# Early weight-sum units: new holding buffers in xnT, GpSimd load, make and store order, and the ACT wait before the compacted columns are filled

A Trainium2 kernel in raw Bass, reviewed for correctness before it was run.

## The reference

~~~python
import numpy as np
import jax
import jax.numpy as jnp
def _softmax(x, axis=-1):
    return jax.nn.softmax(x, axis=axis)
def _gelu(x):
    return jax.nn.gelu(x, approximate=True)
def _silu(x):
    return jax.nn.silu(x)
def _sigmoid(x):
    return jax.nn.sigmoid(x)
def _layernorm(x, axis=-1, eps=1e-05):
    m = jnp.mean(x, axis=axis, keepdims=True)
    v = jnp.var(x, axis=axis, keepdims=True)
    return (x - m) / jnp.sqrt(v + eps)
def _scatter_add(tgt, idx, src, axis=0):
    return tgt.at[idx].add(src)
def _segment_sum(src, seg, n):
    return jax.ops.segment_sum(src, seg, n)
kernel_name = 'mk_recurrent_d1_jaxref_r2_9564ea'
def setup_inputs(seed: int=0):
    np.random.seed(seed)
    _w = jnp.asarray
    def _L0_attn_setup():
        import jax, jax.numpy as jnp
        import numpy as np
        D_MODEL = 1024
        N_HEADS = 16
        HEAD_DIM = D_MODEL // N_HEADS
        SCALE = HEAD_DIM ** (-0.5)
        key = jax.random.key(seed)
        ks = jax.random.split(key, 9)
        B, L, D = (4, 2048, D_MODEL)
        s = 1.0 / np.sqrt(D)
        inp = {'x': jax.random.normal(ks[0], (B, L, D), dtype=jnp.float32)}
        inp['Wq'] = jax.random.normal(ks[1], (D, D), dtype=jnp.float32) * s
        inp['bq'] = jnp.zeros((D,), dtype=jnp.float32)
        inp['Wk'] = jax.random.normal(ks[2], (D, D), dtype=jnp.float32) * s
        inp['bk'] = jnp.zeros((D,), dtype=jnp.float32)
        inp['Wv'] = jax.random.normal(ks[3], (D, D), dtype=jnp.float32) * s
        inp['bv'] = jnp.zeros((D,), dtype=jnp.float32)
        inp['Wo'] = jax.random.normal(ks[4], (D, D), dtype=jnp.float32) * s
        inp['bo'] = jnp.zeros((D,), dtype=jnp.float32)
        return inp
    _L0_attn_in = _L0_attn_setup()
    def _L0_ffn_setup():
        import jax, jax.numpy as jnp
        import numpy as np
        E = 8
        K = 2
        CAP = 256
        H = 1024
        F = 4096
        key = jax.random.key(seed)
        ks = jax.random.split(key, 6)
        inp = {'hidden_states': jax.random.normal(ks[0], (2, 512, H), jnp.float32), 'router_w': jax.random.normal(ks[1], (E, H), jnp.float32) * (0.01 / np.sqrt(H)), 'w1': jax.random.normal(ks[2], (F, H), jnp.float32) * (1.0 / np.sqrt(H)), 'b1': jax.random.normal(ks[3], (F,), jnp.float32) * 0.01, 'w2': jax.random.normal(ks[4], (H, F), jnp.float32) * (1.0 / np.sqrt(F)), 'b2': jax.random.normal(ks[5], (H,), jnp.float32) * 0.01}
        return inp
    _L0_ffn_in = _L0_ffn_setup()
    _d = {'L0_attn_x': _L0_attn_in['x'], 'L0_attn_Wq': _L0_attn_in['Wq'], 'L0_attn_bq': _L0_attn_in['bq'], 'L0_attn_Wk': _L0_attn_in['Wk'], 'L0_attn_bk': _L0_attn_in['bk'], 'L0_attn_Wv': _L0_attn_in['Wv'], 'L0_attn_bv': _L0_attn_in['bv'], 'L0_attn_Wo': _L0_attn_in['Wo'], 'L0_attn_bo': _L0_attn_in['bo'], 'L0_ffn_router_w': _L0_ffn_in['router_w'], 'L0_ffn_w1': _L0_ffn_in['w1'], 'L0_ffn_b1': _L0_ffn_in['b1'], 'L0_ffn_w2': _L0_ffn_in['w2'], 'L0_ffn_b2': _L0_ffn_in['b2']}
    _x0 = _d['L0_attn_x']
    _d['L0_attn_x'] = jax.random.normal(jax.random.fold_in(jax.random.key(seed), 1), (4, 1024, 1024), dtype=_x0.dtype)
    del _x0
    return _d
def reference(L0_attn_x, L0_attn_Wq, L0_attn_bq, L0_attn_Wk, L0_attn_bk, L0_attn_Wv, L0_attn_bv, L0_attn_Wo, L0_attn_bo, L0_ffn_router_w, L0_ffn_w1, L0_ffn_b1, L0_ffn_w2, L0_ffn_b2):
    def _L0_attn_ref(x, Wq, bq, Wk, bk, Wv, bv, Wo, bo):
        import jax, jax.numpy as jnp
        import numpy as np
        D_MODEL = 1024
        N_HEADS = 16
        HEAD_DIM = D_MODEL // N_HEADS
        SCALE = HEAD_DIM ** (-0.5)
        B, L, D = x.shape
        H, Hd = (N_HEADS, HEAD_DIM)
        q = jnp.einsum('bld,ed->ble', x, Wq) + bq
        k = jnp.einsum('bld,ed->ble', x, Wk) + bk
        v = jnp.einsum('bld,ed->ble', x, Wv) + bv
        phi_q = jax.nn.elu(q) + 1.0
        phi_k = jax.nn.elu(k) + 1.0
        phi_q = phi_q.reshape(B, L, H, Hd)
        phi_k = phi_k.reshape(B, L, H, Hd)
        v = v.reshape(B, L, H, Hd)
        kv_sum = jnp.cumsum(phi_k * v, axis=1)
        context = (phi_q * kv_sum).reshape(B, L, D) * SCALE
        return jnp.einsum('bld,ed->ble', context, Wo) + bo
    def _L0_ffn_ref(hidden_states, router_w, w1, b1, w2, b2):
        import jax, jax.numpy as jnp
        import numpy as np
        E = 8
        K = 2
        CAP = 256
        H = 1024
        F = 4096
        orig_shape = hidden_states.shape
        x = hidden_states.reshape(-1, H)
        N = x.shape[0]
        logits = x @ router_w.T
        probs = jax.nn.softmax(logits, axis=-1)
        top_p, top_i = jax.lax.top_k(probs, K)
        expert_flat = top_i.T.reshape(-1)
        probs_flat = top_p.T.reshape(-1)
        token_idx = jnp.tile(jnp.arange(N), K)
        onehot = (expert_flat[:, None] == jnp.arange(E)[None, :]).astype(jnp.int32)
        pos = jnp.take_along_axis(jnp.cumsum(onehot, axis=0), expert_flat[:, None], axis=1)[:, 0] - 1
        keep = pos < CAP
        dest = expert_flat * CAP + pos
        dest_m = jnp.where(keep, dest, E * CAP)
        buf = jnp.zeros((E * CAP, H), x.dtype).at[dest_m].set(x[token_idx], mode='drop')
        h = jax.nn.gelu(buf @ w1.T + b1, approximate=False) @ w2.T + b2
        gathered = jnp.where(keep[:, None], h[jnp.where(keep, dest, 0)], 0.0) * probs_flat[:, None]
        out = jnp.zeros_like(x).at[token_idx].add(gathered)
        return out.reshape(orig_shape)
    x = L0_attn_x
    xn = _layernorm(x, axis=-1)
    s = _L0_attn_ref(xn, L0_attn_Wq, L0_attn_bq, L0_attn_Wk, L0_attn_bk, L0_attn_Wv, L0_attn_bv, L0_attn_Wo, L0_attn_bo)
    g = _silu(_L0_ffn_ref(xn, L0_ffn_router_w, L0_ffn_w1, L0_ffn_b1, L0_ffn_w2, L0_ffn_b2))
    x = x + s * g
    return x
_drawn_inputs = setup_inputs
def setup_inputs(seed=0):
    import zlib
    import numpy as np
    out = dict(_drawn_inputs(seed))
    spreads = {'L0_attn_bq': (0.0, 0.432),
     'L0_attn_bk': (0.0, 0.333),
     'L0_attn_bv': (0.0, 0.1),
     'L0_attn_bo': (0.0, 2.0)}
    factors = {'L0_ffn_b1': 8.0, 'L0_ffn_b2': 8.0}
    for name, (base, spread) in spreads.items():
        noise = np.random.default_rng([zlib.crc32(name.encode()), seed]).standard_normal(out[name].shape)
        drawn = base * np.exp(spread * noise) if base else spread * noise
        out[name] = jnp.asarray(drawn.astype(out[name].dtype))
    for name, factor in factors.items():
        out[name] = (out[name] * factor).astype(out[name].dtype)
    return out
~~~

## The kernel before

This version passed the check below.

Parts that the change does not touch are left out, as marked.

~~~python
from contextlib import ExitStack
import numpy as np
import concourse.bass as bass
from concourse import mybir
F32 = mybir.dt.float32
F16 = mybir.dt.float16
I32 = mybir.dt.int32
U32 = mybir.dt.uint32
ALU = mybir.AluOpType
ACT = mybir.ActivationFunctionType
AX = mybir.AxisListType
ds = bass.ds
P = 128
TOKENS, D, F = 4096, 1024, 4096
SEQ = 1024
EXPERTS, TOPK, CAPACITY = 8, 2, 256
HEAD_DIM = 64
SCALE = HEAD_DIM ** -0.5
EPS = 1e-5
TILES = TOKENS // P
TOKEN_BLOCKS = TOKENS // 512
SEQ_TILES = SEQ // P
CH = D // P
SLOTS = EXPERTS * CAPACITY
SLOT_TILES = SLOTS // P
BLOCK = 512
BLOCKS = SLOTS // BLOCK
WIDE = SLOTS + P
GROUP = 32
NO_ROW = 8192
GF = 512
ATT_GROUPS, FFN_GROUPS = D // GF, F // GF
GROUPS = ATT_GROUPS + FFN_GROUPS
HALVES = 2
STEPS = HALVES * GROUPS
QUADS = 2 * STEPS
PAIRS = 4
HALF_TILES = SLOT_TILES // HALVES
XS, WS, KVS = 2.0 ** 5, 2.0 ** 8, 2.0 ** 4
WM, CS, HS = 2.0 ** 6, 1.0, 2.0 ** 2
HI, LO = 0, 1
PASSES = ((HI, HI), (HI, LO), (LO, HI))
UP = (1, 2, 6, 7, 5, 4, 3)
DOWN = (2, 1, 6, 5, 3, 7, 4)
A_OF = {1: "11", 2: "12", 3: "S4", 4: "22", 5: "S1", 6: "S2", 7: "S3"}
B_OF = {1: "11", 2: "21", 3: "22", 4: "T4", 5: "T1", 6: "T2", 7: "T3"}
A_NAMES = ("11", "12", "S2", "S1", "S4", "S3", "22")
UP_A = [A_OF[p] for p in UP]
DOWN_A = [A_OF[p] for p in DOWN]
C11, C12, C21, C22 = range(4)
DOWN_INTO = (C11, C11, C21, C22, C12, C22, C21)
DOWN_STARTS = (True, True, False, False, False, True, False)
# ... lines 53 to 65 left out
def build(nc, x, x_t, w_kv, router, w_up, w_down, b_k, b_v, b_q, b_o, b_1, b_2, out):
    kvs_dram = nc.dram_tensor("kvs_dram", (CH, P, WIDE), F32, kind="Internal").ap()
    s_dram = nc.dram_tensor("s_dram", (SLOT_TILES, P, D), F32, kind="Internal").ap()
    meta_dram = nc.dram_tensor("meta_dram", (SLOTS, 2), I32, kind="Internal").ap()
    xop_dram = nc.dram_tensor("xop_dram", (7, P, 2, 4, BLOCK), F16, kind="Internal").ap()
    xraw_dram = nc.dram_tensor("xraw_dram", (2, P, 2, 4, 2 * BLOCK), F16, kind="Internal").ap()
    up_dram = nc.dram_tensor("up_dram", (2 * GROUPS, 7, P, 2, BLOCK), F16, kind="Internal").ap()
    up_sums = nc.dram_tensor("up_sums", (2 * GROUPS, P, 4, BLOCK), F32, kind="Internal").ap()
    down_sums = nc.dram_tensor("down_sums", (GROUPS, P, 4, 2 * BLOCK), F32, kind="Internal").ap()
    down_dram = nc.dram_tensor("down_dram", (GROUPS, 7, P, 2, 2, BLOCK), F16, kind="Internal").ap()
    x_tiles = x.rearrange("(t p) d -> t p d", p=P)
    win_dram = kvs_dram.rearrange("c p s -> p c s")
    with ExitStack() as ctx:
        def sb(name, shape, dt):
            return ctx.enter_context(nc.sbuf_tensor(name, shape, dt))
        def sem(name):
            return ctx.enter_context(nc.semaphore(name))
        arena = sb("arena", [P, 33 * 1024], F32)
        xnT = sb("xnT", [P, 2, CH, WIDE], F16)
        wkv = arena[:, 0:16 * 1024].bitcast(F16).rearrange("p (q h e) -> p q h e", q=2 * CH, h=2)
        def part(at, n):
            at += 16
            return arena[:, at * 1024:at * 1024 + n * 1024]
        x_in = [part(u, 1) for u in range(2)]
        x_hl = [part(2 + u, 1).bitcast(F16).rearrange("p (h d) -> p h d", h=2) for u in range(2)]
        xT = [part(4 + u, 1).bitcast(F16).rearrange("p (h c t) -> p h c t", h=2, c=CH) for u in range(2)]
        k_raw, k_exp, v_raw = part(6, 1), part(7, 1), part(8, 1)
        kv_hl = part(9, 1).bitcast(F16).rearrange("p (h e) -> p h e", h=2)
        window = [part(10 + u, 1).rearrange("p (c s) -> p c s", c=CH) for u in range(2)]
        bk_row, bv_row = part(12, 1), part(13, 1)
        sum_ring = [part(n, 1).rearrange("p (b n) -> p b n", b=4) for n in (15, 14, 16)]
        acc = arena[:, 0:8192].rearrange("p (t c e) -> p t c e", t=PAIRS, c=4)
        t_stage = arena[:, 0:8192].bitcast(F16).rearrange("p (i h c s) -> p i h c s", i=4, h=2, c=4)
        US, DS = 4, 3
        spare = sb("spare", [P, BLOCK], F32)
        up_stage = [arena[:, 8192 + BLOCK * u:8192 + BLOCK * (u + 1)] for u in range(US - 1)] + [spare[:, :]]
        down_stage = [arena[:, 9728 + 2 * BLOCK * u:9728 + 2 * BLOCK * (u + 1)] for u in range(DS)]
        b_row = arena[:, 12800:12800 + D]
        up_blocks = arena[:, 13824:13824 + 5 * BLOCK].bitcast(F16).rearrange("p (j h n) -> p j h n", j=5, h=2)
        g_ops = arena[:, 16384:16384 + 14 * BLOCK].bitcast(F16).rearrange("p (i c h s) -> p i c h s", i=7, c=2, h=2)
        g_stage = arena[:, 23552:23552 + 6 * BLOCK].rearrange("p (b s) -> p b s", b=6)
        down_ring = arena[:, 26624:26624 + 14 * BLOCK].bitcast(F16).rearrange("p (j c h e) -> p j c h e", j=7, c=2, h=2)
        xnT_f = xnT[:, :, :, :].rearrange("p h c s -> p (h c s)").bitcast(F32)
        xnT_rows = xnT_f.rearrange("p (r s) -> p r s", r=2 * CH)
        HOLE = BLOCK // 2
        KQ = 3
        kvq = [xnT_rows[:, 8 + 2 * u:10 + 2 * u, HOLE:2 * HOLE] for u in range(2)]
        copy_a = xnT_rows[:, 0:8, SLOTS // 2:WIDE // 2]
        copy_b = xnT_rows[:, 8:16, SLOTS // 2:WIDE // 2]
        def up_ring(j):
            if j < 5:
                return up_blocks[:, j, :, :]
            return xnT[:, 0, 2 * (j - 5):2 * (j - 5) + 2, BLOCK:2 * BLOCK]
        X_AT = {"11": (0, 0), "21": (4, 0), "22": (4, BLOCK), "T3": (0, 3 * BLOCK), "T1": (0, 2 * BLOCK),
                "T2": (4, 2 * BLOCK), "T4": (4, 3 * BLOCK)}
        X_NAMES = list(X_AT)
        def x_op(name):
            c, s = X_AT[name]
            return xnT[:, :, c:c + 4, s:s + BLOCK]
        def x_sum(half, s, b):
            if half:
                return t_stage[:, 2 * s + b]
            return x_op((("T1", "T3"), ("T4", "T2"))[s][b])
        UP_AT = {"11": 0, "12": 1, "22": 2, "S1": 0, "S4": 1, "S2": 2, "S3": 3}
        DOWN_AT = {"11": 0, "22": 2, "21": 3, "T2": 0, "T3": 1, "T1": 2, "T4": 3}
        LATE_UNITS = 12
        late_sums = xnT_rows[:, 8:12, HOLE:2 * HOLE]
        UNITS = [("up", k, c) for k in range(3) for c in range(2)]
        for n in range(GROUPS):
            UNITS += [("down", n, c) for c in range(4)]
            UNITS += [("up", k, c) for k in (2 * n + 3, 2 * n + 4) if k < 2 * GROUPS for c in range(2)]
        def stored(eng, units):
            for u in range(3):
                last = [i for i in range(units) if i % 3 == u][-1:]
                for i in last:
                    eng.wait_ge(sum_stored[u], 16 * (i // 3 + 1))
        G_STAGE = {"11": 0, "12": 1, "S4": 1, "22": 2, "21": 3, "S3": 3, "S2": 4, "S1": 5}
        def g_block(name):
            return g_stage[:, G_STAGE[name], :]
        def in_rows(a):
            return a.rearrange("p (r s) -> p r s", r=8)
        def in_halves(a):
            return a.rearrange("p (r s) -> p r s", r=2)
        def fs(i, half):
            if half:
                return xnT_rows[:, 4 + i % 4 + 8 * (i // 4), 0:1024]
            return arena[:, 8192 + 1024 * (i % 4):8192 + 1024 * (i % 4 + 1)]
        WL = 7
        def table(at, name_dims, **dims):
            n = int(np.prod(list(dims.values())))
            at += 1024 * CH
            return xnT_f[:, at:at + n].rearrange(name_dims, **dims)
        N4 = TOPK * EXPERTS * TILES
        by_choice = dict(k=TOPK, e=EXPERTS, t=TILES)
        totals = table(0, "p (k e t) -> p k e t", **by_choice)
        running = table(N4, "p (k e t) -> p k e t", **by_choice)
        place = table(2 * N4, "p (k e t) -> p k e t", **by_choice)
        run_mask = table(3 * N4, "p (a t) -> p a t", a=TOPK * EXPERTS, t=TILES)
        top_v = table(4 * N4, "p (t e) -> p t e", t=TILES, e=EXPERTS)
        top_i = table(4 * N4 + 256, "p (t e) -> p t e", t=TILES, e=EXPERTS).bitcast(U32)
        chosen = xnT_f[:, 1024 * CH + 4 * N4 + 512:1024 * CH + 4 * N4 + 768].bitcast(F16)\
            .rearrange("p (k e t) -> p k e t", **by_choice)
        sums_x = table(4 * N4 + 768, "p (t e) -> p t e", t=TILES, e=EXPERTS + 1)
        iota_i = xnT_f[:, 1024 * CH + 4 * N4 + 1100:1024 * CH + 4 * N4 + 1100 + P].bitcast(I32)
        ones_f = xnT_f[:, 1024 * CH + 4 * N4 + 1300:1024 * CH + 4 * N4 + 1300 + P]
        top_f = table(4 * N4 + 1500, "p (k t) -> p k t", k=TOPK, t=TILES)
        by_expert = [xnT_f[:, 12288 + BLOCK * u:12288 + BLOCK * (u + 1)] for u in range(2)]
        meet = xnT_f[:, 13312:13312 + EXPERTS + 1]
        xt_in = [xnT_f[:, 4 * 1024 * u:4 * 1024 * (u + 1)].rearrange("p (c t) -> p c t", c=CH) for u in range(2)]
        kv_stage = [xnT_f[:, 13824 + 1024 * c:13824 + 1024 * (c + 1)] for c in range(3)] + [part(n, 1) for n in (10, 11, 14, 15)]
        kv_first = part(16, 1).bitcast(F16).rearrange("p (h e) -> p h e", h=2)
        x_hl_third = part(14, 1).bitcast(F16).rearrange("p (h d) -> p h d", h=2)
        x_hl_fourth = xnT[:, LO, 5:7, BLOCK:3 * BLOCK]
        ident = sb("ident", [P, P], F16)
        nident = sb("nident", [P, P], F16)
        before = xnT_f[:, 13568:13568 + P // 2].bitcast(F16)
        ones = xnT_f[:, 13632:13632 + P // 2].bitcast(F16)
        iota = spare[:, 0:P]
        select = [spare[:, P * (u + 1):P * (u + 1) + P // 2].bitcast(F16) for u in range(2)]
        upto = [spare[:, P * 3 + P // 2 * u:P * 3 + P // 2 * (u + 1)].bitcast(F16) for u in range(2)]
        rw_f = xnT_f[:, 16896:16896 + CH * GROUP].rearrange("p (c e) -> p c e", c=CH)
        no_sums = xnT_f[:, 17152:17152 + P]
        rw_sum = sb("rw_sum", [P, EXPERTS], F32)
        routing = sb("routing", [P, 2 * TILES * EXPERTS + 2 * TOPK * TILES], F32)
        logits = routing[:, 0:TILES * EXPERTS].rearrange("p (t e) -> p t e", e=EXPERTS)
        small = routing[:, TILES * EXPERTS:2 * TILES * EXPERTS].rearrange("p (n t) -> p n t", t=TILES)
        keep, prob = (routing[:, 2 * TILES * EXPERTS + u * TOPK * TILES:2 * TILES * EXPERTS + (u + 1) * TOPK * TILES]
                      .rearrange("p (k t) -> p k t", k=TOPK) for u in range(2))
        kvq.append(routing[:, 0:BLOCK].rearrange("p (r s) -> p r s", r=2))
        bq_c = sb("bq_c", [P, CH], F32)
        b1_c = sb("b1_c", [P, F // P], F32)
        zero_c = sb("zero_c", [P, 1], F16)
        nothing = part(16, 1)[:, 0:BLOCK // 2]
# ... lines 199 to 218 left out
        bank = [ctx.enter_context(nc.psum_tensor(f"pair{i}", [P, 2 * BLOCK], F32)) for i in range(4)]
# ... lines 220 to 238 left out
        front_done, front_read = sem("front_done"), sem("front_read")
        sum_loaded, sum_stored = [sem(f"sum_loaded{u}") for u in range(3)], [sem(f"sum_stored{u}") for u in range(3)]
        sum_made, root_step = sem("sum_made"), sem("root_step")
        kx_loaded = [sem(f"kx_loaded{u}") for u in range(2)]
        stats_ready, var_ready, rstd_ready = (sem(n) for n in ("stats_ready", "var_ready", "rstd_ready"))
        kx_ready, kxhi_ready, kxlo_ready = sem("kx_ready"), sem("kxhi_ready"), sem("kxlo_ready")
        kv_summed, sums_read = sem("kv_summed"), sem("sums_read")
        rows_turned = [sem(f"rows_turned{u}") for u in range(2)]
        proj_done, proj_read = sem("proj_done"), sem("proj_read")
# ... lines 248 to 271 left out
        INV_XW = 1.0 / (XS * WS)
        INV_XM = 1.0 / (XS * WM)
        ORDER = tuple(range(GROUPS)) + (1, 2, 3, 4, 5, 0) + tuple(range(6, GROUPS))
        AGAIN = GROUPS + 5
# ... lines 276 to 285 left out
        DOWN_A_ORDER = tuple(DOWN_A)
# ... lines 287 to 319 left out
        X_ORDER = (0, 1, 2, 3, 6, 7, 8, 9, 10, 4, 5, 11, 14, 15, 12, 13) + tuple(range(16, 32))
        VALUES = ("11", "22", "12", "21")
        LAST = STEPS - 1
        def last_at(j, t):
            return 14 * LAST + 14 * (t // 2) + 2 * LAST_ADDS[t // 2].index(j) + t % 2
        LAST_ADDS = ((1, 2, 3, 0, 4, 5, 6), (1, 0, 2, 3, 4, 5, 6))
        LAST_TILES = (0, 1, 4, 5, 2, 3, 6, 7)
# ... lines 327 to 331 left out
        DOWN_IN_CHAIN = (False, True, True, True, True, False, False)
# ... lines 333 to 341 left out
        TRANSPOSED, KEPT = ((bank[0], bank[1]), (bank[0], bank[0]), (bank[0], bank[0])), (bank[2], bank[3])
# ... lines 343 to 353 left out
        def _(sp):
# ... lines 355 to 449 left out
            def load_up_op(a):
# ... lines 451 to 455 left out
                if name[0] == "S":
                    stored(sp, UNITS.index(("up", k, 1)) + 1)
                src = (up_sums if name[0] == "S" else w_up)[k, :, UP_AT[name], :]
                sp.dma_start(up_at(a), src).then_inc(up_loaded[a % US], 16)
            def load_down_op(d):
# ... lines 461 to 464 left out
                if name[0] == "T":
                    stored(sp, UNITS.index(("down", n, 3)) + 1)
                src = (down_sums[n] if name[0] == "T" else w_down[n].rearrange("p (b c) n -> p b (c n)", b=4))
                sp.dma_start(down_stage[d % DS], src[:, DOWN_AT[name], :]).then_inc(down_loaded[d % DS], 16)
# ... lines 469 to 564 left out
                sp.wait_ge(up_saved[j], 16 * (2 * GROUPS - 2))
                sp.dma_start(up_ring(j), up_dram[weights_of(2 * GROUPS), j]).then_inc(up_w[j], 16)
            save_down(GROUPS - 1, (5, 6))
            sp.wait_ge(s_stored, 64)
            load_s(0, range(PAIRS))
            sp.wait_ge(down_added, 14 * (GROUPS - 1))
            load_row(b_2)
            for j in range(7):
                sp.wait_ge(down_saved[j], 16 * GROUPS)
            load_down(GROUPS)
            n0, k0 = GROUPS, 2 * GROUPS
            load_up(k0 + 1)
            load_up(k0 + 2)
            def load_up_again(k):
                if k == 2 * AGAIN:
                    for i in range(PAIRS):
                        sp.wait_ge(fin_stored[i], 32)
                for j in range(7):
                    load_up_op(7 * (2 * GROUPS + k % 2) + j)
            for n in range(n0, STEPS):
                if n < STEPS - 1:
                    (load_up_again if n + 1 == AGAIN else load_up)(2 * n + 3)
                    load_down(n + 1)
                    if n == n0:
                        load_row(b_o)
                    if n < STEPS - 2:
                        (load_up_again if n + 2 == AGAIN else load_up)(2 * n + 4)
                else:
                    sp.wait_ge(up_done, 7 * QUADS)
                    sp.wait_ge(s_stored, 128)
                    load_s(1, range(PAIRS))
            for i in range(HALF_TILES):
                sp.wait_ge(fs_loaded[i], 32)
        @block.gpsimd
        def _(pool):
            ch = Chain(pool, pool_consts)
            nc.gpsimd.memset(rw_f[:, :, EXPERTS:EXPERTS + 1], 1.0)
            ch.step(nc.gpsimd.memset(rw_f[:, :, EXPERTS + 1:GROUP], 0.0))
            ch.step(nc.gpsimd.memset(ones_f, 1.0))
            nc.gpsimd.memset(no_sums, 0.0).then_inc(win_ready, 1)
            nc.gpsimd.memset(ones[:, :], 1.0)
            nc.gpsimd.memset(zero_c[:, :], 0.0)
            nc.gpsimd.memset(nident[:, :], 0.0)
            nc.gpsimd.memset(rstd_t[:, :], 0.0)
            nc.gpsimd.memset(rank[:, TILES:TILES + 2], 0.0)
            nc.gpsimd.memset(rank_kept[:, TILES:TILES + 2], -1.0)
            nc.gpsimd.memset(run_mask[:, :, :], 1.0)
            nc.gpsimd.memset(go_on[:, :], 1.0)
            nc.gpsimd.iota(iota_i, [[1, P]], base=0, channel_multiplier=0)
            nc.gpsimd.iota(meta[:, :, 0], [[P, TILES]], base=0, channel_multiplier=1)
            nc.gpsimd.memset(meta_s[:, :, 0], NO_ROW)
            nc.gpsimd.memset(meta_s[:, :, 1], 0)
            ch.link(nc.gpsimd.memset(ident[:, :], 0.0))
            for t in range(0, TILES + 2, SEQ_TILES):
                nc.gpsimd.memset(go_on[:, t:t + 1], 0.0)
            nc.gpsimd.memset(run_mask[:, :, 0:1], 0.0)
            nc.gpsimd.affine_select(out=before[:, :], in_=ones[:, :], pattern=[[1, P]], compare_op=ALU.is_gt,
                                    fill=0.0, base=0, channel_multiplier=-1)
            ch.link(nc.gpsimd.affine_select(out=ident[:, :], in_=ident[:, :], pattern=[[-1, P]],
                                            compare_op=ALU.not_equal, fill=1.0, base=0,
                                            channel_multiplier=1))
            nc.gpsimd.affine_select(out=nident[:, :], in_=nident[:, :], pattern=[[-1, P]],
                                    compare_op=ALU.not_equal, fill=-1.0, base=0, channel_multiplier=1).then_inc(const_ready, 1)
            pool.dma_start(meta_dram.rearrange("(p t) c -> p t c", p=P), meta_s[:, :, :]).then_inc(meta_filled, 16)
            def unit_at(u):
                return late_sums if u >= len(UNITS) - LATE_UNITS else sum_ring[u % 3]
            def load_unit(u):
                kind, n, c = UNITS[u]
                src = w_up[n] if kind == "up" else w_down[n].rearrange("p (b c) n -> p b (c n)", b=4)
                pool.dma_start(unit_at(u), src[:, :, c * (BLOCK // 2):(c + 1) * (BLOCK // 2)]).then_inc(sum_loaded[u % 3], 16)
            def store_unit(u):
                kind, n, c = UNITS[u]
                to = up_sums[n] if kind == "up" else down_sums[n]
                pool.wait_ge(sum_made, 4 * u + 4)
                pool.dma_start(to[:, :, c * (BLOCK // 2):(c + 1) * (BLOCK // 2)], unit_at(u)).then_inc(sum_stored[u % 3], 16)
            def up_unit(u):
                w11, w12, w22, w21 = (unit_at(u)[:, b, :] for b in range(4))
                pool.wait_ge(sum_loaded[u % 3], 16 * (u // 3 + 1))
                nc.gpsimd.tensor_tensor(w21, w11, w21, ALU.subtract).then_inc(sum_made, 1)
                pool.wait_ge(sum_made, 4 * u + 1)
                nc.gpsimd.tensor_tensor(w22, w22, w21, ALU.subtract).then_inc(sum_made, 1)
                pool.wait_ge(sum_made, 4 * u + 2)
                nc.gpsimd.tensor_tensor(w11, w22, w11, ALU.add).then_inc(sum_made, 1)
                nc.gpsimd.tensor_tensor(w12, w12, w22, ALU.subtract).then_inc(sum_made, 1)
            def down_unit(u):
                w11, w12, w22, w21 = (unit_at(u)[:, b, :] for b in range(4))
                pool.wait_ge(sum_loaded[u % 3], 16 * (u // 3 + 1))
                nc.gpsimd.tensor_tensor(w12, w22, w12, ALU.subtract).then_inc(sum_made, 1)
                pool.wait_ge(sum_made, 4 * u + 1)
                nc.gpsimd.tensor_tensor(w11, w12, w11, ALU.add).then_inc(sum_made, 1)
                pool.wait_ge(sum_made, 4 * u + 2)
                nc.gpsimd.tensor_tensor(w22, w22, w11, ALU.subtract).then_inc(sum_made, 1)
                nc.gpsimd.tensor_tensor(w21, w21, w11, ALU.subtract).then_inc(sum_made, 1)
            def make_unit(u):
                if UNITS[u][0] == "up":
                    up_unit(u)
                else:
                    down_unit(u)
                store_unit(u)
            in_time = len(UNITS) - LATE_UNITS
            pool.wait_ge(wkv_ready, 14)
            pool.wait_ge(chosen_ready, TOKEN_BLOCKS)
            load_unit(0)
            pool.wait_ge(front_done, kept_in(2, LO))
            load_unit(1)
            for u in range(in_time):
                make_unit(u)
                if u + 2 < in_time:
                    if u == 0:
                        pool.wait_ge(kv_summed, 1)
                    else:
                        pool.wait_ge(sum_stored[(u - 1) % 3], 16 * ((u - 1) // 3 + 1))
                    load_unit(u + 2)
            def save_s(n, sums):
                half = n // GROUPS
                for c, added in sums:
                    pool.wait_ge(down_added, 14 * n + added)
                    tile = HALF_TILES * half + PAIRS * (c // 2)
                    e = slice((c % 2) * BLOCK, (c % 2 + 1) * BLOCK)
                    pool.dma_start(s_dram[tile:tile + PAIRS, :, e].rearrange("t p e -> p t e"), acc[:, :, c, :])\
                      .then_inc(s_stored, 16)
            FIRST_SUMS, LAST_SUMS = ((C11, 4), (C12, 10)), ((C22, 12), (C21, 14))
            out_rows = out.rearrange("(n r p) d -> n p r d", n=8, p=8)
            x_rows = x.rearrange("(n r p) d -> n p r d", n=8, p=8)
            pool.wait_ge(meta_ready, 1)
            pool.wait_ge(meta_filled, 16)
            for i, n in enumerate((0, 1, 2, 3, 4, 5, 6, 8)):
                if n > FFN_GROUPS - 1:
                    save_s(FFN_GROUPS - 1, FIRST_SUMS + LAST_SUMS)
                for p in range(8):
                    pool.wait_ge(down_done, 28 * n + 4 * min(p, 6) + 4)
                    if p < 4:
                        t = 4 * i + p
                        pool.indirect_dma_start(
                            meta_dram, bass.IndirectOffsetOnAxis(ap=slot_i[:, t:t + 1].bitcast(U32), axis=0),
                            meta[:, t, :], None, bounds_check=SLOTS - 1, oob_is_err=False).then_inc(meta_stored, 16)
                    pool.dma_start(out_rows[i, p], x_rows[i, p]).then_inc(copied, 16)
                    u = in_time + 2 * i + p // 4
                    if u < len(UNITS):
                        if p % 4 == 0:
                            if u == in_time:
                                pool.wait_ge(xsum_done, 32)
                            else:
                                pool.wait_ge(sum_stored[(u - 1) % 3], 16 * ((u - 1) // 3 + 1))
                            load_unit(u)
                        elif p % 4 == 2:
                            make_unit(u)
            pool.wait_ge(meta_stored, 16 * TILES)
            pool.dma_start(meta_s[:, :, :], meta_dram.rearrange("(t p) c -> p t c", p=P)).then_inc(meta_loaded, 16)
            def add_rows(half, i):
                st = HALF_TILES * half + i
                pool.wait_ge(fin_ready, HALF_TILES + LAST_TILES.index(i) + 1 if half else i + 1)
                pool.indirect_dma_start(
                    out, bass.IndirectOffsetOnAxis(ap=meta_s[:, st, 0:1].bitcast(U32), axis=0), fs(i, half), None,
                    bounds_check=TOKENS - 1, oob_is_err=False, compute_op=ALU.add).then_inc(fin_stored[i % PAIRS], 16)
            pool.wait_ge(meta_loaded, 16)
            pool.wait_ge(copied, 16 * 64)
            for i in range(PAIRS):
                add_rows(0, i)
            for i in range(PAIRS, HALF_TILES):
                pool.wait_ge(fin_stored[i - PAIRS], 16)
                pool.dma_start(fs(i, 0), s_dram[i]).then_inc(fs_loaded[i], 16)
            for i in range(PAIRS, HALF_TILES):
                add_rows(0, i)
            save_s(GROUPS + FFN_GROUPS - 1, FIRST_SUMS + LAST_SUMS)
            pool.wait_ge(up_done, 7 * QUADS)
            pool.wait_ge(s_stored, 128)
            for i in range(PAIRS, HALF_TILES):
                pool.dma_start(fs(i, 1), s_dram[HALF_TILES + i]).then_inc(fs_loaded[i], 16)
            for i in LAST_TILES:
                add_rows(1, i)
            for i in range(PAIRS):
                pool.wait_ge(fin_stored[i], 64)
        @block.scalar
        def _(act):
            act.dma_start(rw_in, router).then_inc(router_loaded, 16)
            def copy(dst, src):
# ... lines 742 to 758 left out
                act.wait_ge(front_done, kept_in(t, h))
                apart(act)
                copy(xnT[:, h, :, at], all_chunks(src or KEPT[h])).then_inc(front_read, 1)
            def exp_k(t, half):
                act.wait_ge(proj_read, 4 + 4 * t + half + 1)
                act.wait_ge(kv_ready, 2 * t + half + 1)
                e = slice(half * BLOCK, (half + 1) * BLOCK)
                nc.scalar.activation(k_exp[:, e], k_raw[:, e], ACT.Exp)
                nc.scalar.activation(k_raw[:, e], k_raw[:, e], ACT.Relu).then_inc(kexp_ready, 1)
            def high_kv(t, half, to):
                act.wait_ge(kv_ready, 2 + 2 * t + half + 1)
                e = slice(half * BLOCK, (half + 1) * BLOCK)
                nc.scalar.activation(to[:, HI, e], v_raw[:, e], ACT.Copy, scale=KVS).then_inc(kvhi_ready, 1)
            high_wkv(0, 1)
            high_x(0, 1, x_hl[0])
            high_wkv(2)
            copy_scores(0)
            copy_turned(0, HI)
            copy_turned(0, LO)
            high_wkv(3, 4, 5, 6, 7)
            copy_scores(1)
            high_wkv(8, 9)
            exp_k(0, 0)
            exp_k(0, 1)
            high_x(1, 2, x_hl[1])
            high_wkv(10, 11)
            copy_turned(1, HI)
            copy_scores(2)
            copy_turned(1, LO)
            high_wkv(12, 13, 14)
            copy_scores(3)
            high_wkv(15)
            split_ready(act, 12)
            high_x(0, 3, x_hl_third)
            copy_scores(4)
            copy_scores(5)
            high_kv(0, 0, kv_first)
            high_kv(0, 1, kv_first)
            copy_scores(6)
            exp_k(1, 0)
            copy_scores(7)
            exp_k(1, 1)
            copy_turned(2, HI)
            split_ready(act, 15)
            high_x(1, 4, x_hl_fourth)
            copy_turned(2, LO)
            high_kv(1, 0, kv_hl)
            high_kv(1, 1, kv_hl)
            act.wait_ge(tables_ready, 1)
            copy_kept(0, HI, slice(0, P))
            copy_kept(0, LO, slice(0, P))
            act.wait_ge(tables_ready, 2)
            at = act.value_load(start_i[0:1, 2:3], min_val=0, max_val=SLOTS)
            copy_kept(1, HI, ds(at, P))
            copy_kept(1, LO, ds(at, P))
            exp_k(2, 0)
            at = act.value_load(start_i[0:1, 3:4], min_val=0, max_val=SLOTS)
            copy_kept(2, HI, ds(at, P))
            copy_kept(2, LO, ds(at, P))
            exp_k(2, 1)
            at = act.value_load(start_i[0:1, 4:5], min_val=0, max_val=SLOTS)
            copy_kept(3, HI, ds(at, P), kept_bank(0, HI))
            copy_kept(3, LO, ds(at, P), kept_bank(0, LO))
            high_x(0, 5, x_hl[0])
            act.wait_ge(rows_turned[1], 32)
            act.wait_ge(tables_ready, 3)
            kept = act.value_load(start_i[0:1, TILES + 1:TILES + 2], min_val=0, max_val=SLOTS)
            tails = act.value_load(loops_i[0:1, 1:2], min_val=1, max_val=SLOT_TILES + 1)
            with act.Fori(0, tails) as n:
                at = nc.s_assert_within(kept + n * P, 0, SLOTS)
                for h in (HI, LO):
                    copy(xnT[:, h, :, ds(at, P)], zero_c[:, :].unsqueeze(2).to_broadcast((P, CH, P)))
            copy(act_scratch[:, :], zero_c[:, :]).then_inc(x_filled, 1)
            act.wait_ge(x_filled, 1)
            act.wait_ge(kv_summed, 2)
            high_kv(2, 0, kv_hl)
            high_kv(2, 1, kv_hl)
            def tile(t, u):
                exp_k(t, 0)
                at = act.value_load(start_i[0:1, ds(t + 2, 1)], min_val=0, max_val=SLOTS)
                copy_kept(t + 1, HI, ds(at, P), kept_bank(u, HI))
                exp_k(t, 1)
                copy_kept(t + 1, LO, ds(at, P), kept_bank(u, LO))
                high_x(u, t + 3, x_hl[u])
                high_kv(t, 0, kv_hl)
                high_kv(t, 1, kv_hl)
            tile(3, 1)
            pairs = act.value_load(loops_i[0:1, 0:1], min_val=3, max_val=TILES // 2)
            with act.Fori(2, pairs) as g:
                for u in range(2):
                    tile(2 * g + u, u)
            act.wait_ge(biases_loaded, 32)
            def high_x_sum(i):
                half, s, c, b = 1 - i // 16, i % 16 // 8, i % 8 // 2, i % 2
                act.wait_ge(xsum_done, X_ORDER.index(i) + 1)
                nc.scalar.activation(x_sum(half, s, b)[:, HI, c, :], out_bank(2 * c + b), ACT.Copy).then_inc(xsum_hi, 1)
            def high_up(k, j):
                a = split_up(k, j)
                act.wait_ge(up_loaded[a % US], 16 * (a // US + 1))
                if k:
                    act.wait_ge(up_done, 7 * (k - 1) + j + 1)
                    if 2 < k < 2 * GROUPS:
                        act.wait_ge(up_saved[j], 16 * (k - 2))
                nc.scalar.activation(up_ring(j)[:, HI, :], up_at(a), ACT.Copy, scale=WM).then_inc(up_hi, 1)
            def high_down(n, j):
                d = 7 * n + j
                act.wait_ge(down_loaded[d % DS], 16 * (d // DS + 1))
                if n:
                    act.wait_ge(down_done, 28 * (n - 1) + 4 * j + 4)
                    act.wait_ge(down_saved[j], 16 * n)
                elif j == 4:
                    stored(act, len(UNITS) - LATE_UNITS)
                nc.scalar.activation(down_ring[:, j, :, HI, :], down_stage[d % DS].rearrange("p (c n) -> p c n", c=2),
                                     ACT.Copy, scale=WM).then_inc(down_hi, 1)
            def keep_product(k, i, dst, j):
                act.wait_ge(up_done, 7 * k + j + 1)
                src = chain_bank(k)
                nc.scalar.activation(dst, in_rows(src), ACT.Copy).then_inc(copy_ready, 1)
            def keep_p1(k):
                if k:
                    act.wait_ge(quad_sum, 4 * (k - 1) + 3)
                keep_product(k, 0, copy_a, UP.index(1))
            def keep_p16(k):
                if k:
                    act.wait_ge(quad_sum, 4 * (k - 1) + 2)
                keep_product(k, 1, copy_b, UP.index(6))
            def keep_p165(k):
                act.wait_ge(quad_sum, 4 * k + 1)
                keep_product(k, 2, copy_a, UP.index(5))
            KVQS = [(k, i) for k in range(QUADS) if is_attention(k // 2) for i in range(4)]
            KVQ_HALF = len(KVQS) // HALVES
# ... lines 890 to 964 left out
            def quad(k):
# ... lines 966 to 1030 left out
                if k % (2 * GROUPS) == 2 * FFN_GROUPS - 2:
                    if half == 0:
                        act.wait_ge(sums_stored, 16)
                        act.wait_ge(xsum_done, 24)
                        act.wait_ge(meta_ready, 1)
                        stored(act, len(UNITS))
                    for a in range(KQ):
                        load_kvq(KVQ_HALF * half + a)
# ... lines 1039 to 1071 left out
        def _(dve):
# ... lines 1073 to 1287 left out
            def sums(u, t, last=False):
                dve.wait_ge(kv_summed, t)
                dve.wait_ge(win_stored, 16 * t + 16)
                dve.wait_ge(win_ready, t + 1)
# ... lines 1292 to 1653 left out
        def _(pe):
# ... lines 1655 to 1787 left out
            def sum_kv(u, par, src=kv_hl):
                for c in range(CH):
                    for h in (HI, LO):
                        ins = mm(bank[2 + u][:, c * P:(c + 1) * P], src[:, h, c * P:(c + 1) * P], upto[par][:, :],
                                 start=(h == HI), stop=(h == LO))
                ins.then_inc(kv_summed, 1)
            def tile(t, u, turns):
                pe.wait_ge(rows_turned[u], turns)
# ... lines 1796 to 1973 left out
def kernel(L0_attn_x, L0_attn_Wq, L0_attn_bq, L0_attn_Wk, L0_attn_bk, L0_attn_Wv, L0_attn_bv, L0_attn_Wo,
# ... lines 1975 to 2001 left out
    args = [nc.dram_tensor(n, a.shape, F32, kind="ExternalInput").ap() for n, a in arrays.items()]
    out = nc.dram_tensor("out", (TOKENS, D), F32, kind="ExternalOutput").ap()
# ... lines 2004 to 2007 left out
~~~

## The change

The GpSimd weight-sum pipeline used to start slowly, because ring slots 1 and 2 only come free late in the front phase. The change gives the first three units their own holding areas in columns of `xnT` that are idle once routing has read its input blocks. Units 0 to 3 can then be loaded at once, and three of them summed and stored before `front_done`. ACT waits for those three stores before it fills the `xnT` columns with zeros and later token tiles.

~~~diff
--- before.py
+++ after.py
@@ -129,8 +129,11 @@
         UP_AT = {"11": 0, "12": 1, "22": 2, "S1": 0, "S4": 1, "S2": 2, "S3": 3}
         DOWN_AT = {"11": 0, "22": 2, "21": 3, "T2": 0, "T3": 1, "T1": 2, "T4": 3}
         LATE_UNITS = 12
         late_sums = xnT_rows[:, 8:12, HOLE:2 * HOLE]
+        EARLY_UNITS = 3
+        early_sums = [xnT_rows[:, 0:4, HOLE:2 * HOLE], xnT_rows[:, 0:4, 2 * HOLE:3 * HOLE],
+                      xnT_rows[:, 4:8, HOLE:2 * HOLE]]
         UNITS = [("up", k, c) for k in range(3) for c in range(2)]
         for n in range(GROUPS):
             UNITS += [("down", n, c) for c in range(4)]
             UNITS += [("up", k, c) for k in (2 * n + 3, 2 * n + 4) if k < 2 * GROUPS for c in range(2)]
@@ -626,8 +629,10 @@
             nc.gpsimd.affine_select(out=nident[:, :], in_=nident[:, :], pattern=[[-1, P]],
                                     compare_op=ALU.not_equal, fill=-1.0, base=0, channel_multiplier=1).then_inc(const_ready, 1)
             pool.dma_start(meta_dram.rearrange("(p t) c -> p t c", p=P), meta_s[:, :, :]).then_inc(meta_filled, 16)
             def unit_at(u):
+                if u < EARLY_UNITS:
+                    return early_sums[u]
                 return late_sums if u >= len(UNITS) - LATE_UNITS else sum_ring[u % 3]
             def load_unit(u):
                 kind, n, c = UNITS[u]
                 src = w_up[n] if kind == "up" else w_down[n].rearrange("p (b c) n -> p b (c n)", b=4)
@@ -663,18 +668,21 @@
                 store_unit(u)
             in_time = len(UNITS) - LATE_UNITS
             pool.wait_ge(wkv_ready, 14)
             pool.wait_ge(chosen_ready, TOKEN_BLOCKS)
-            load_unit(0)
+            for u in range(EARLY_UNITS + 1):
+                load_unit(u)
+            for u in range(EARLY_UNITS):
+                make_unit(u)
             pool.wait_ge(front_done, kept_in(2, LO))
-            load_unit(1)
-            for u in range(in_time):
+            load_unit(EARLY_UNITS + 1)
+            make_unit(EARLY_UNITS)
+            pool.wait_ge(kv_summed, 1)
+            load_unit(EARLY_UNITS + 2)
+            for u in range(EARLY_UNITS + 1, in_time):
                 make_unit(u)
                 if u + 2 < in_time:
-                    if u == 0:
-                        pool.wait_ge(kv_summed, 1)
-                    else:
-                        pool.wait_ge(sum_stored[(u - 1) % 3], 16 * ((u - 1) // 3 + 1))
+                    pool.wait_ge(sum_stored[(u - 1) % 3], 16 * ((u - 1) // 3 + 1))
                     load_unit(u + 2)
             def save_s(n, sums):
                 half = n // GROUPS
                 for c, added in sums:
@@ -820,8 +828,9 @@
             copy_kept(3, HI, ds(at, P), kept_bank(0, HI))
             copy_kept(3, LO, ds(at, P), kept_bank(0, LO))
             high_x(0, 5, x_hl[0])
             act.wait_ge(rows_turned[1], 32)
+            stored(act, EARLY_UNITS)
             act.wait_ge(tables_ready, 3)
             kept = act.value_load(start_i[0:1, TILES + 1:TILES + 2], min_val=0, max_val=SLOTS)
             tails = act.value_load(loops_i[0:1, 1:2], min_val=1, max_val=SLOT_TILES + 1)
             with act.Fori(0, tails) as n:
~~~

## The check

The check is the build for the chip, then a run in the instruction-level simulator with its race detector on. The run must end, and the outputs must be finite and agree with the reference within bounds. The ways it can end:

A. it passes
B. a data race: two accesses to the same memory (SBUF, PSUM or DRAM) that nothing orders, a PSUM bank conflict among them
C. a semaphore race: a wait that different increments can meet, or an increment or clear that is not ordered with a wait and can change what the wait sees
D. deadlock or hang: instructions wait on each other for ever, whether the build finds the cycle, the simulator stops, or the run times out
E. NaN or inf turns up in an output or on the way
F. wrong values: finite, but they differ from the reference by more than the check allows
G. a read of memory that was never written or still holds another tile's data, or an access out of bounds
H. the build refuses the kernel: no space, an operand or instruction that the hardware rules do not allow, or a check of the builder such as low-precision accumulation
I. the chip stops the program with an error

## The review, before the run

**Early buffers against other tenants of xnT.** A row of `xnT_rows` is 1088 fp32 and rows 0–7 are the HI half.
- `early_sums` covers rows 0–3 at fp32 columns 256–767 and rows 4–7 at 256–511. In fp16 columns that is s 512–1535 and s 512–1023.
- The routing tables start at fp32 8192, which is row 7 column 576. The third buffer ends at 7616+512 = 8128, so they are disjoint.
- `x_hl_fourth`, `kv_stage`, `by_expert` and `rw_f` all lie higher, in other rows.
- `xt_in` covers 0–8191 and does overlap. The loads follow `pool.wait_ge(chosen_ready, TOKEN_BLOCKS)`, when every block has been scored. The producer code is not shown, but the count fits.

**ACT writes to the same columns.** Tiles 0–3 are copied before the new wait. Each starts no later than 128·t, so tile 3 ends at column 511 at most. The zero fill and tile 4 come after `stored(act, EARLY_UNITS)`. The place is right.

**Ring slots.**
- Unit 3 takes part 15 under the guard unit 0 had.
- Unit 4 takes part 14 after `front_done`.
- Unit 5 takes part 16 after `kv_summed`.
- From u=4, `sum_stored[(u-1)%3]` is awaited at 32 before unit 6 is loaded, which covers units 0 and 3. Later slot reuse is safe.

**Deadlock.** The first three units wait only on `wkv_ready`, `chosen_ready`, their own loads and their own `sum_made` steps. ACT's new wait therefore closes no cycle. `sum_made` still advances four per unit, in order.

**Load semaphores (least trust).** `load_unit` increments `sum_loaded[u % 3]`. The new `for u in range(EARLY_UNITS + 1): load_unit(u)` issues loads 0, 1, 2 and 3 with no wait between them.
- Loads 0 and 3 both add 16 to `sum_loaded[0]` while both are in flight.
- `up_unit(0)` then waits for `16 * (u // 3 + 1)` = 16. A mixture of partial completions of loads 0 and 3 can meet that wait while unit 0's bytes are still landing in `early_sums[0]`.
- Both DMAs being on the GpSimd queue does not help. The Trainium skill's "DMA: Bandwidth & Descriptors" page says completion is not FIFO, and that two DMAs in flight on one semaphore make such a wait unsound.
- The old order avoided this. Load u+3 was issued only after `make_unit(u+1)`, hence after Pool had waited for load u. At most two loads were in flight, on different semaphores.

**Store semaphores.** The same fault appears again.
- Store 0 and store 3 share `sum_stored[0]`. Formerly load 3 waited for `sum_stored[0]` at 16, so store 3 came after store 0 had completed.
- Now unit 3 is loaded without that wait, and nothing before its store awaits store 0. Pairs 1/4 and 2/5 lose their `sum_stored` wait in the same way, since loads 4 and 5 now wait on `front_done` and `kv_summed` instead.
- ACT's `stored(act, EARLY_UNITS)` waits for 16 on each of the three, and store 3 could help to meet the one on `sum_stored[0]`. SP's `stored(sp, 2)` for the first S operand is equally ambiguous.

A cure is separate load and store semaphores for the early units. Alternatively, load 3 could be delayed until the wait on load 0 has passed, and each of stores 3–5 until its predecessor is stored.

**Shapes and numerics.** Each early buffer is [128, 4, 256] fp32, the shape of `late_sums`. The arithmetic is unchanged, and every byte read has been loaded.

**How it would surface.** The likely timing may give right values, since load 0 is issued first. A detector that asks which increments can satisfy a wait should still stop at the first `sum_loaded[0]` wait. The kernel's existing habit of one semaphore per in-flight slot, even where GpSimd alone issues and waits, suggests that queue order is not accepted as a substitute.

Chances: A 17%, B 7%, C 70%, D 1%, E 1%, F 1%, G 2%, H 1%, I 0%.

Forecast: C.

## The result

The version failed with a semaphore race.

~~~text
SemaphoreRace: Pool (I-2076) waits for semaphore $142 sum_loaded0 >= 16, which can be met by Pool (I-2071) (incremented it to 16) and also by Pool (I-2074) (incremented it to 32): on hardware the wait may pass after either.
~~~

## The repair

A later version passed the same check. Against the failing version:

~~~diff
--- before.py
+++ after.py
@@ -663,28 +663,33 @@
             def make_unit(u):
                 if UNITS[u][0] == "up":
                     up_unit(u)
                 else:
                     down_unit(u)
                 store_unit(u)
             in_time = len(UNITS) - LATE_UNITS
             pool.wait_ge(wkv_ready, 14)
             pool.wait_ge(chosen_ready, TOKEN_BLOCKS)
-            for u in range(EARLY_UNITS + 1):
+            for u in range(EARLY_UNITS):
                 load_unit(u)
-            for u in range(EARLY_UNITS):
+            make_unit(0)
+            load_unit(EARLY_UNITS)
+            for u in range(1, EARLY_UNITS):
                 make_unit(u)
             pool.wait_ge(front_done, kept_in(2, LO))
             load_unit(EARLY_UNITS + 1)
+            pool.wait_ge(sum_stored[0], 16)
             make_unit(EARLY_UNITS)
             pool.wait_ge(kv_summed, 1)
             load_unit(EARLY_UNITS + 2)
             for u in range(EARLY_UNITS + 1, in_time):
+                if u < 2 * EARLY_UNITS:
+                    pool.wait_ge(sum_stored[u % 3], 16)
                 make_unit(u)
                 if u + 2 < in_time:
                     pool.wait_ge(sum_stored[(u - 1) % 3], 16 * ((u - 1) // 3 + 1))
                     load_unit(u + 2)
             def save_s(n, sums):
                 half = n // GROUPS
                 for c, added in sums:
                     pool.wait_ge(down_added, 14 * n + added)
                     tile = HALF_TILES * half + PAIRS * (c // 2)
~~~

## Which parts matter

Each of these was run through the same check:

- only the part of the repair at lines 672 to 674 (from `for u in range(EARLY_UNITS + 1):`) of the failing version: passed the check
- only the part of the repair at lines 678 to 678 (from `make_unit(EARLY_UNITS)`) of the failing version: failed with a semaphore race, as before
- only the part of the repair at lines 682 to 682 (from `make_unit(u)`) of the failing version: failed with a semaphore race, as before

## Why

**The fault.** `load_unit(u)` ends in `.then_inc(sum_loaded[u % 3], 16)`. Units 0 and 3 therefore increment the same semaphore, `sum_loaded[0]`. The failing version issues four loads with no wait between them:

`for u in range(EARLY_UNITS + 1):`
`    load_unit(u)`

With `EARLY_UNITS = 3` these are loads 0, 1, 2 and 3. Only the first and the fourth touch `sum_loaded[0]`. They raise it to 16 and then to 32, the two values in the tool's message. I-2071 and I-2074 are three apart, which fits the first and last of four loads issued in a row.

Next comes `make_unit(0)`. Units 0 to 5 are "up" units, so `up_unit(0)` runs `pool.wait_ge(sum_loaded[u % 3], 16 * (u // 3 + 1))`, which asks for 16. Among the units that use `sum_loaded[0]`, only unit 0 asks for 16. At that point both DMAs may be in flight, and either one's increments can meet the wait. If increments of load 3 help to meet it, the subtraction can read `early_sums[0]` before load 0 has filled it.

The version before the change did not have this overlap. There load 3 was issued at trip u=1, after `make_unit(0)` had waited for load 0. In the failing version loads 0 and 3 are the only early pair on one semaphore that can be in flight together: loads 4 and 5 are issued after `make_unit(1)` and `make_unit(2)`.

**What removes it.** The part at lines 672 to 674 passes the check alone. It issues loads 0 to 2, then `make_unit(0)`, then `load_unit(EARLY_UNITS)`. Pool cannot reach load 3 until the wait for 16 has passed, and at that time load 0 is the only incrementer of `sum_loaded[0]`. Unit 3's own wait asks for 32, which needs both loads. This is a cure: the order is enforced, and the check is not merely silenced. The price is that load 3 starts later, still before `front_done` is awaited.

**What does not.** The other two parts add `pool.wait_ge(sum_stored[0], 16)` before `make_unit(EARLY_UNITS)`, and `pool.wait_ge(sum_stored[u % 3], 16)` for trips u=4 and u=5. Each of them alone failed with a semaphore race, as before. They order store 3 after store 0, 4 after 1 and 5 after 2, and have nothing to do with the reported error.

**Not settled.** Without those store waits, Pool does not wait on `sum_stored[0]` between store 0 and store 3, although both increment it and ACT waits for 16 there through `stored(act, EARLY_UNITS)`. The run with only the load part passed all the same. Either a line left out above orders the stores, or the checker judges this case safe for a reason not shown. The store waits look like a safeguard that this check does not require; as long as no other order of the stores is shown, that pass is no reason to leave them out on a chip.

## On a chip

It could do harm. By the Trainium skill's "DMA: Bandwidth & Descriptors" page, each DMA raises its semaphore in single steps from up to 16 engines, and two DMAs in flight on one semaphore can together fill the count while the first has not fully landed, which was observed on trn2 as stale partitions. Here the stale bytes would go into the unit 0 sums stored in `up_sums`; how often is not shown.

## The review in hindsight

The forecast was right, and the deciding step was counting which loads share a semaphore once the guards between them were gone: "Loads 0 and 3 both add 16 to `sum_loaded[0]` while both are in flight", set against unit 0's wait for 16. Comparing with the old issue order showed what had been lost. The proposed alternative, to hold load 3 until the wait on load 0 has passed, is what the deciding part of the repair does.

One claim was too strong. Under store semaphores the review says "The same fault appears again." The run with only the load part left pairs 1/4 and 2/5 as they were and passed, so this check finds no fault in those two; that part also moves load 3 behind store 0, so the run does not judge pair 0/3 as reviewed. The printed code shows no wait on a pair's own `sum_stored` semaphore between its two stores, so the suspicion was fair, but for pairs 1/4 and 2/5 it should have been marked as open. Between a store of units 0 to 2 and its successor stand more unit work and the waits on `front_done` or `kv_summed`, whose producers lie partly in lines left out.

## What to carry to other kernels

When a change prefetches deeper, give the completion semaphores the same audit as the buffers: new buffers for extra loads do not by themselves keep the waits sound if the semaphores are still taken modulo the old depth. For each wait on a DMA semaphore, list every increment of it that can land before the wait passes; if a later transfer that the wait's count leaves out is among them, it has to be ordered after the earlier one's completion or moved to another semaphore, or the wait has to ask for the total of both. Issuing both DMAs from one queue in order does not make the wait safe.
